# A change to a kernel

A Trainium2 kernel in Tile for eight cores. Each change is traced through the code before it is run; then its result is given, and at the end why.

## The inputs

From the reference program:

~~~python
kernel_name = 'mk_hybrid_d1_jaxref_r8_28cec6'
~~~

The reference program's inputs, by name, type and shape, before any split over the cores:

~~~text
L0_attn_a_x: bfloat16 [4, 512, 256]
L0_attn_a_w_y: bfloat16 [256, 256]
L0_attn_a_b_y: bfloat16 [256]
L0_attn_a_w_x: bfloat16 [256, 256]
L0_attn_a_b_x: bfloat16 [256]
L0_attn_a_conv_w: bfloat16 [4, 256]
L0_attn_a_conv_b: bfloat16 [256]
L0_attn_a_a_param: bfloat16 [256]
L0_attn_a_w_ig: bfloat16 [256, 256]
L0_attn_a_b_ig: bfloat16 [256]
L0_attn_a_w_ag: bfloat16 [256, 256]
L0_attn_a_b_ag: bfloat16 [256]
L0_attn_a_w_out: bfloat16 [256, 256]
L0_attn_a_b_out: bfloat16 [256]
L0_attn_b_wq: bfloat16 [256, 256]
L0_attn_b_wk: bfloat16 [256, 256]
L0_attn_b_wv: bfloat16 [256, 256]
L0_attn_b_tau: bfloat16 [1]
L0_attn_b_nu: bfloat16 [1]
L0_ffn_gate_w: bfloat16 [16, 256]
L0_ffn_w1: bfloat16 [16, 256, 176]
L0_ffn_w2: bfloat16 [16, 176, 256]
L0_ffn_sw1: bfloat16 [1, 256, 176]
L0_ffn_sw2: bfloat16 [1, 176, 256]
~~~

## The kernel

This version passes the check below. Lines that stand in the diff are not repeated here, as marked.

~~~python
from concourse import mybir, bass
from concourse.libnrt import (
    PhysicalAddress,
    get_dma_mask_from_physical,
    logical_to_physical_core_id,
    TRN2_NUM_CORES_PER_NODE as NODE,
)
from concourse.masks import make_identity
ACT = mybir.ActivationFunctionType
ALU = mybir.AluOpType
AX = mybir.AxisListType
F32 = mybir.dt.float32
BF = mybir.dt.bfloat16
ALL = [list(range(8))]
EPS = 1e-5
def input_shard_spec():
    return {
        "L0_attn_a_x": (("core_a", "core_b"), "hbm", None),
        "L0_attn_b_wq": ("hbm", None),
        "L0_attn_b_wk": ("hbm", None),
        "L0_attn_b_wv": ("hbm", None),
    }
_PHYS = {}
def _phys(node_id):
    if node_id not in _PHYS:
        _PHYS[node_id] = [logical_to_physical_core_id(l, node_id, trn_type="TRN2") for l in range(NODE)]
    return _PHYS[node_id]
def arms(tc):
    for arm in tc.SwitchCoreId([mybir.EngineType.Pool], n=2 * NODE):
        phys = _phys(arm.node_id_4 & 1)
        l = phys.index(arm.pa.phys)
        first = l - l % 8
        yield l % 8, arm.pa.phys, phys[first:first + 8]
def mask_of(src, dst, n, taken=0):
    free = get_dma_mask_from_physical(src, dst) & ~taken
    es = [e for e in range(16) if free >> e & 1][:n]
    assert len(es) == n
    return sum(1 << e for e in es)
def transfer(out, in_, dst, mask, sem):
    pa = PhysicalAddress.from_phys(dst)
    return bass.RemoteDMATransfer(
        dma_engine_mask=mask,
        srcs=[in_],
        dsts=[bass.Dst(out, rid=pa.rid, pnc=pa.pnc, write_sem=sem)],
    )
def kernel(tc, ins, outs):
    nc = tc.nc
    A = lambda n: ins["L0_attn_a_" + n]
    B = lambda n: ins["L0_attn_b_" + n]
    Fn = lambda n: ins["L0_ffn_" + n]
    out = outs[0]
    V, S, G, T = nc.vector, nc.scalar, nc.gpsimd, nc.tensor
    import contextlib
    with contextlib.ExitStack() as es:
        cst = es.enter_context(tc.sbuf_pool(name="cst", bufs=1))
        wk_ = es.enter_context(tc.sbuf_pool(name="wrk", bufs=2))
        ps = es.enter_context(tc.psum_pool(name="ps", bufs=2))
        def tl(shape, dt, name):
            return cst.tile(shape, dt, name=name)
        def big(name="big"):
            return ps.tile([128, 1024], F32, tag="big", name=name)
        def sm(name="sm"):
            return ps.tile([128, 512], F32, tag="sm", name=name)
        def smb(name="smb"):
# ... lines 65 to 106 stand in the diff
        for i, n in enumerate(["wq", "wk", "wv"]):
            nc.sync.dma_start(out=wqkv[:, i, :], in_=B(n)[:, :])
# ... lines 109 to 129 stand in the diff
        G.tensor_scalar(out=mrow[:, 0:3], in0=mrow[:, 0:3], scalar1=hm[0:5, 0:1], scalar2=None, op0=ALU.max)
# ... lines 131 to 257 stand in the diff
        with tc.collective(replica_groups=ALL, shared_outs=[h0[:]], sems=1, alternate_barrier_sems=True) as cc:
            for r, me, chip in arms(tc):
                cc.remote_dma_fused([transfer(h0[:], hsnd[:, r % 2], chip[r ^ 1], mask_of(me, chip[r ^ 1], 4), cc.sems[0].sem)])
# ... lines 261 to 269 stand in the diff
            V.tensor_scalar(out=wo2[:, c, :], in0=wo[:, c, :], scalar1=h0[:, c:c + 1], scalar2=None, op0=ALU.mult)
        x1 = tl([128, 2, 256], F32, "x1")
        po = [acc("po"), acc("po")]
        for b in range(2):
            T.matmul(out=po[b][:, 0:256], lhsT=ones[:], rhs=bo[:], start=True, stop=False)
            for c in range(2):
                T.matmul(out=po[b][:, 0:256], lhsT=hy[:, c, b * 128:(b + 1) * 128], rhs=wo[:, c, :], start=False, stop=False)
        prep_weights()
        for b in range(2):
# ... lines 279 to 288 stand in the diff
                    T.matmul(out=pg[:, b * 16:(b + 1) * 16], lhsT=xt[:, c, b * 128:(b + 1) * 128], rhs=gwT[:, c, :], start=c == 0, stop=c == 1)
            s = wk_.tile([128, 2, 16], F32, name="s")
            S.activation(out=s[:], in_=pg[:, 0:32].rearrange("p (b e) -> p b e", b=2), func=ACT.Tanh, scale=0.5)
            V.tensor_scalar(out=s[:], in0=s[:], scalar1=0.5, scalar2=0.5, op0=ALU.mult, op1=ALU.add)
            sv = s[:].rearrange("p b (g i j) -> p (b g) i j", i=2, j=2)
            mx = wk_.tile([128, 8, 2], F32, name="mx")
            mn = wk_.tile([128, 8, 2], F32, name="mn")
            V.tensor_tensor(out=mx[:], in0=sv[:, :, :, 0], in1=sv[:, :, :, 1], op=ALU.max)
            V.tensor_tensor(out=mn[:], in0=sv[:, :, :, 0], in1=sv[:, :, :, 1], op=ALU.min)
            gs = wk_.tile([128, 8], F32, name="gs")
            t2 = wk_.tile([128, 8], F32, name="t2")
            t3 = wk_.tile([128, 8], F32, name="t3")
            V.tensor_tensor(out=gs[:], in0=mx[:, :, 0], in1=mx[:, :, 1], op=ALU.max)
            V.tensor_tensor(out=t2[:], in0=mx[:, :, 0], in1=mx[:, :, 1], op=ALU.min)
            V.tensor_tensor(out=t3[:], in0=mn[:, :, 0], in1=mn[:, :, 1], op=ALU.max)
            V.tensor_tensor(out=t2[:], in0=t2[:], in1=t3[:], op=ALU.max)
            V.tensor_tensor(out=gs[:], in0=gs[:], in1=t2[:], op=ALU.add)
            gv = gs[:].rearrange("p (b i j) -> p b i j", b=2, i=2)
            m4 = wk_.tile([128, 2, 2], F32, name="m4")
            n4 = wk_.tile([128, 2, 2], F32, name="n4")
            V.tensor_tensor(out=m4[:], in0=gv[:, :, :, 0], in1=gv[:, :, :, 1], op=ALU.max)
            V.tensor_tensor(out=n4[:], in0=gv[:, :, :, 0], in1=gv[:, :, :, 1], op=ALU.min)
            th2 = wk_.tile([128, 2], F32, name="th2")
            th3 = wk_.tile([128, 2], F32, name="th3")
            V.tensor_tensor(out=th2[:], in0=m4[:, :, 0], in1=m4[:, :, 1], op=ALU.min)
            V.tensor_tensor(out=th3[:], in0=n4[:, :, 0], in1=n4[:, :, 1], op=ALU.max)
            V.tensor_tensor(out=th2[:], in0=th2[:], in1=th3[:], op=ALU.max)
            gm = wk_.tile([128, 2, 4], F32, name="gm")
            V.tensor_tensor(out=gm[:], in0=gs[:].rearrange("p (b g) -> p b g", b=2), in1=th2[:].unsqueeze(2).to_broadcast([128, 2, 4]), op=ALU.is_ge)
            V.tensor_tensor(out=s[:].rearrange("p b (g i) -> p (b g) i", g=4), in0=s[:].rearrange("p b (g i) -> p (b g) i", g=4),
                            in1=gm[:].rearrange("p b g -> p (b g)").unsqueeze(2).to_broadcast([128, 8, 4]), op=ALU.mult)
            m8 = wk_.tile([128, 2, 8], F32, name="m8")
            for b in range(2):
                V.max(out=m8[:, b, :], in_=s[:, b, :])
            dn = wk_.tile([128, 2], F32, name="dn")
            V.scalar_tensor_tensor(out=dn[:], in0=m8[:, :, 0], scalar=1e-20, in1=m8[:, :, 1], op0=ALU.add, op1=ALU.add)
            V.reciprocal(out=dn[:], in_=dn[:])
            cb = wk_.tile([128, 2, 16], BF, name="cb")
            for b in range(2):
                V.scalar_tensor_tensor(out=cbm[:, b, :], in0=s[:, b, :], scalar=m8[:, b, 1:2], in1=s[:, b, :], op0=ALU.is_ge, op1=ALU.mult)
                V.tensor_scalar(out=cb[:, b, :], in0=cbm[:, b, :], scalar1=dn[:, b:b + 1], scalar2=None, op0=ALU.mult)
            pcb = smb("pcb")
            for b in range(2):
# ... lines 332 to 365 stand in the diff
        xn3 = layernorm(x2, "ln2")
        xt3 = tl([128, 2, 256], BF, "xt3")
        transpose_x(xn3, xt3, 0)
        xa = tl([128, 2, 2, 256], BF, "xa")
        with tc.collective(replica_groups=ALL, shared_outs=[xa[:]], sems=1, alternate_barrier_sems=True) as cc:
            for r, me, chip in arms(tc):
                m1 = mask_of(me, chip[r ^ 1], 8)
                m2 = mask_of(me, me, 8, m1)
# ... lines 374 to 401 stand in the diff
        def scores(hd, kb, o):
            g, j = hd // 4, hd % 4
            T.matmul(out=o, lhsT=qkT[32 * j:32 * j + 32, 2 + g, kb * 128:(kb + 1) * 128], rhs=qkT[32 * j:32 * j + 32, g, kb * 128:512], start=True, stop=True)
        def pvmm(hd):
            for qb in range(4):
                for kb in range(qb + 1):
                    o = OFF[kb] + (qb - kb) * 128
                    T.matmul(out=pv[qb // 2][:, (qb % 2) * 256 + hd * 32:(qb % 2) * 256 + hd * 32 + 17], lhsT=pT[:, hd, o:o + 128], rhs=qkv[:, kb, 16 + hd, 0:17], start=kb == 0, stop=kb == qb)
        for j in range(4):
            p3 = sm("p3")
            for i in range(2):
                hd = j + 4 * i
                p1 = big("p1")
                scores(hd, 0, p1[:, 0:512])
                scores(hd, 1, p1[:, 512:896])
                scores(hd, 3, p1[:, 896:1024])
                scores(hd, 2, p3[:, i * 256:(i + 1) * 256])
                S.activation(out=pT[:, hd, 0:1024], in_=p1[:], func=ACT.Exp)
            for i in range(2):
                S.activation(out=pT[:, j + 4 * i, 1024:1280], in_=p3[:, i * 256:(i + 1) * 256], func=ACT.Exp)
            for i in range(2):
                hd = j + 4 * i
                for o in OFF:
                    V.tensor_tensor(out=pT[:, hd, o:o + 128], in0=pT[:, hd, o:o + 128], in1=tri[:], op=ALU.mult)
                pvmm(hd)
        att = tl([128, 4, 8, 16], BF, "att")
        rec = tl([128, 4, 8], F32, "rec")
        for i in range(2):
            pvv = pv[i][:].rearrange("p (q h d) -> p (q h) d", q=2, d=32)
            rr = rec[:, 2 * i:2 * i + 2, :].rearrange("p q h -> p (q h)")
            V.reciprocal(out=rr, in_=pvv[:, :, 16])
            V.tensor_scalar(out=rr, in0=rr, scalar1=tnf[:, 1:2], scalar2=None, op0=ALU.mult)
            V.tensor_tensor(out=att[:, 2 * i:2 * i + 2].rearrange("p q h d -> p (q h) d"), in0=pvv[:, :, 0:16], in1=rr.unsqueeze(2).to_broadcast([128, 16, 16]), op=ALU.mult)
        atr = tl([128, 2, 2, 128], BF, "atr")
        with tc.collective(replica_groups=ALL, shared_outs=[atr[:]], sems=1, alternate_barrier_sems=True) as cc:
            for r, me, chip in arms(tc):
                p = r % 2
                m1 = mask_of(me, chip[r ^ 1], 8)
                m2 = mask_of(me, me, 8, m1)
                src = lambda hf: att[:, 2 * hf:2 * hf + 2].rearrange("p q h d -> p q (h d)")
                cc.remote_dma_fused([transfer(atr[:, p], src(1 - p), chip[r ^ 1], m1, cc.sems[0].sem),
                                     transfer(atr[:, p], src(p), me, m2, cc.sems[0].sem)])
            cc.wait_inc(cc.sems[0], 16, acquire=[atr[:]])
        x3 = tl([128, 2, 256], F32, "x3")
        for b in range(2):
            V.tensor_tensor(out=x3[:, b, :].rearrange("p (s c) -> p s c", s=2), in0=x2[:, b, :].rearrange("p (s c) -> p s c", s=2), in1=atr[:, :, b, :], op=ALU.add)
        yo = tl([128, 2, 256], BF, "yo")
        moe(x3, "ln3", lambda b, p: V.tensor_tensor(out=yo[:, b, :], in0=p, in1=x3[:, b, :], op=ALU.add))
        with tc.collective(replica_groups=ALL, shared_outs=[fin[:]], sems=1, alternate_barrier_sems=True) as cc:
            for r, me, chip in arms(tc):
                cc.remote_dma_fused([transfer(fin[:, r], yo[:], chip[0], mask_of(me, chip[0], 16 if r < 4 else 8), cc.sems[0].sem)])
                if r == 0:
                    cc.wait_inc(cc.sems[0], 96, acquire=[fin[:]])
        ov = out[:, :, :].rearrange("b t d -> (b t) d").rearrange("(r k p) d -> p r k d", p=128, k=2)
        for i in range(2):
            (nc.sync if i == 0 else nc.scalar).dma_start(out=ov[:, 4 * i:4 * i + 4], in_=fin[:, 4 * i:4 * i + 4])
~~~

## The check

Each version is built for the chip and then run in the instruction-level simulator with its race detector on. The run must end, and the outputs must be finite and agree with the reference within bounds. A version can fail by a data race, a semaphore race, a deadlock, NaN or inf, wrong values, a read of memory that it has not written, or a refusal by the build. The simulator fills memory that was never written with NaN and refuses most reads of bytes that still belong to an earlier tile. Tile gives a tile its slot at its first write; tiles of one tag take their slots in the order in which the code first writes them, while other ready work may be reordered; a deadlock over slots is found when the kernel is built.

## Change 1, to the kernel above

~~~diff
--- before.py
+++ after.py
@@ -65,42 +65,52 @@
             return ps.tile([128, 1024], BF, tag="sm", name=name)
         def acc(name="acc"):
             return ps.tile([128, 512], F32, tag="acc", name=name)
+        es.enter_context(tc.manual_schedule(engines={mybir.EngineType.Activation}))
+        V_ = lambda ap: ap.rearrange("p (q c) -> p c q", c=2)
         x0 = tl([128, 2, 256], BF, "x0")
         nc.sync.dma_start(out=x0[:], in_=A("x")[0].rearrange("(b p) d -> p b d", p=128))
         wx = tl([128, 2, 256], BF, "wx")
-        nc.scalar.dma_start(out=wx[:], in_=A("w_x")[:, :].rearrange("(c p) l -> p c l", p=128))
+        nc.scalar.dma_start(out=wx[:], in_=A("w_x")[:, :].rearrange("(p c) l -> p c l", c=2))
+        vecs = tl([128, 4, 2], BF, "vecs")
+        def ldvec(i, n):
+            nc.sync.dma_start(out=vecs[:, i, :], in_=A(n)[:].rearrange("(p c) -> p c", c=2))
+        ldvec(0, "a_param")
         cwb = tl([128, 4, 256], BF, "cwb")
         nc.scalar.dma_start(out=cwb[:], in_=A("conv_w")[:, :].partition_broadcast(128))
         wy = tl([128, 2, 256], BF, "wy")
-        nc.sync.dma_start(out=wy[:], in_=A("w_y")[:, :].rearrange("(c p) l -> p c l", p=128))
-        vecs = tl([128, 4, 2], BF, "vecs")
-        for i, n in enumerate(["a_param", "b_ag", "b_ig", "b_y"]):
-            nc.sync.dma_start(out=vecs[:, i, :], in_=A(n)[:].rearrange("(c p) -> p c", p=128))
-        wig = tl([128, 2, 256], BF, "wig")
-        wag = tl([128, 2, 256], BF, "wag")
-        nc.sync.dma_start(out=wag[:], in_=A("w_ag")[:, :].rearrange("(c p) l -> p c l", p=128))
-        nc.sync.dma_start(out=wig[:], in_=A("w_ig")[:, :].rearrange("(c p) l -> p c l", p=128))
+        nc.sync.dma_start(out=wy[:], in_=A("w_y")[:, :].rearrange("(p c) l -> p c l", c=2))
         cw4 = tl([4, 256], BF, "cw4")
         bxb = tl([4, 256], BF, "bxb")
         brow = tl([5, 256], BF, "brow")
-        nc.scalar.dma_start(out=cw4[:], in_=A("conv_w")[:, :])
-        nc.scalar.dma_start(out=bxb[:], in_=A("b_x")[:].partition_broadcast(4))
-        nc.scalar.dma_start(out=brow[4:5, :], in_=A("conv_b")[:].partition_broadcast(1))
+        nc.sync.dma_start(out=cw4[:], in_=A("conv_w")[:, :])
+        nc.sync.dma_start(out=bxb[:], in_=A("b_x")[:].partition_broadcast(4))
+        nc.sync.dma_start(out=brow[4:5, :], in_=A("conv_b")[:].partition_broadcast(1))
+        ldvec(3, "b_y")
+        ldvec(1, "b_ag")
+        ldvec(2, "b_ig")
+        wig = tl([128, 2, 256], BF, "wig")
+        wag = tl([128, 2, 256], BF, "wag")
+        nc.sync.dma_start(out=wag[:], in_=A("w_ag")[:, :].rearrange("(p c) l -> p c l", c=2))
+        nc.sync.dma_start(out=wig[:], in_=A("w_ig")[:, :].rearrange("(p c) l -> p c l", c=2))
         wo = tl([128, 2, 256], BF, "wo")
-        nc.sync.dma_start(out=wo[:], in_=A("w_out")[:, :].rearrange("(c p) l -> p c l", p=128))
+        nc.sync.dma_start(out=wo[:], in_=A("w_out")[:, :].rearrange("(p c) l -> p c l", c=2))
         bo = tl([1, 256], BF, "bo")
         nc.sync.dma_start(out=bo[:], in_=A("b_out")[:].partition_broadcast(1))
         gw = tl([16, 256], BF, "gw")
         nc.sync.dma_start(out=gw[:], in_=Fn("gate_w")[:, :])
-        w1 = tl([128, 2, 17 * 176], BF, "w1")
-        w1v = w1[:].rearrange("p c (e h) -> p c e h", h=176)
+        w1 = tl([128, 17, 2, 176], BF, "w1")
+        w1d = Fn("w1")
+        for q in range(4):
+            nc.sync.dma_start(out=w1[:, 4 * q:4 * q + 4], in_=w1d[4 * q:4 * q + 4].rearrange("e (p c) h -> p e c h", c=2))
+        nc.sync.dma_start(out=w1[:, 16], in_=Fn("sw1")[0].rearrange("(p c) h -> p c h", c=2))
         w2 = tl([128, 24, 256], BF, "w2")
-        w1d = Fn("w1")
-        for c in range(2):
-            nc.sync.dma_start(out=w1v[:, c, 0:16, :], in_=w1d[:, c * 128:(c + 1) * 128, :].rearrange("e p h -> p e h"))
-        nc.sync.dma_start(out=w1v[:, :, 16, :], in_=Fn("sw1")[0].rearrange("(c p) h -> p c h", p=128))
-        w2d = Fn("w2")[:, :, :].rearrange("e h d -> (e h) d")
-        nc.sync.dma_start(out=w2[:, 0:22, :], in_=w2d.rearrange("(c p) d -> p c d", p=128))
+        w2d = Fn("w2")
+        for q in range(2):
+            nc.sync.dma_start(out=w2[:, 8 * q:8 * q + 8, :], in_=w2d[8 * q:8 * q + 8, 0:128, :].rearrange("e p d -> p e d"))
+        for q in range(4):
+            nc.sync.dma_start(out=w2[32 * q:32 * q + 32, 16:20, :], in_=w2d[:, 128:160, :].rearrange("(i q) p d -> q p i d", q=4)[q])
+        for q in range(8):
+            nc.sync.dma_start(out=w2[16 * q:16 * q + 16, 20:22, :], in_=w2d[:, 160:176, :].rearrange("(i q) p d -> q p i d", q=8)[q])
         nc.sync.dma_start(out=w2[:, 22, :], in_=Fn("sw2")[0, 0:128, :])
         nc.sync.dma_start(out=w2[0:48, 23, :], in_=Fn("sw2")[0, 128:176, :])
         wqkv = tl([128, 3, 256], BF, "wqkv")
@@ -109,21 +119,24 @@
         tn = tl([128, 2], BF, "tn")
         nc.sync.dma_start(out=tn[:, 0:1], in_=B("tau")[:].partition_broadcast(128))
         nc.sync.dma_start(out=tn[:, 1:2], in_=B("nu")[:].partition_broadcast(128))
+        fin = tl([128, 8, 2, 256], BF, "fin")
+        nc.sync.dma_start(out=fin[:].rearrange("p r b d -> p r (b d)"), in_=A("x")[0].rearrange("(p b) d -> p (b d)", p=128).unsqueeze(1).to_broadcast([128, 8, 512]))
         S.preload_act_table_set("natural_log_exp_and_others")
+        ident = tl([128, 128], BF, "ident")
+        make_identity(nc, ident[:])
+        wrm = tl([128, 256], BF, "wrm")
+        V.memset(wrm[:], 0.0)
         hsrc = tl([128, 2], F32, "hsrc")
-        G.memset(hsrc[:, 0:1], 1.0)
-        G.memset(hsrc[:, 1:2], 0.0)
+        V.memset(hsrc[:, 0:1], 1.0)
+        V.memset(hsrc[:, 1:2], 0.0)
         hm = tl([128, 1], F32, "hm")
         with tc.collective(replica_groups=ALL, shared_outs=[hm[:]], sems=1, alternate_barrier_sems=True) as cc:
             for r, me, chip in arms(tc):
                 cc.remote_dma_fused([transfer(hm[:], hsrc[:, r % 2:r % 2 + 1], chip[r ^ 1], mask_of(me, chip[r ^ 1], 4), cc.sems[0].sem)])
             cc.wait_inc(cc.sems[0], 4, acquire=[hm[:]])
-        mh = tl([128, 1], F32, "mh")
-        G.memset(mh[:], -0.5)
-        ph = tl([128, 1], F32, "ph")
-        G.memset(ph[:], 0.5)
-        ident = tl([128, 128], BF, "ident")
-        make_identity(nc, ident[:])
+        pwm = big("pwm")
+        for i in range(14):
+            T.matmul(out=pwm[:, 0:256], lhsT=wrm[:, 0:128], rhs=wrm[:], start=True, stop=True)
         mrow = tl([5, 256], BF, "mrow")
         G.memset(mrow[:], 1.0)
         G.affine_select(out=mrow[:, 0:3], in_=mrow[:, 0:3], pattern=[[1, 3]], compare_op=ALU.is_ge, fill=0.0, base=-3, channel_multiplier=1)
@@ -131,127 +144,123 @@
         ones = tl([1, 128], BF, "ones")
         G.memset(ones[:], 1.0)
         G.tensor_tensor(out=brow[0:4, :], in0=cw4[:], in1=bxb[:], op=ALU.mult)
-        wk = tl([128, 2, 4, 256], BF, "wk")
-        for k in range(4):
-            G.tensor_tensor(out=wk[:, :, k, :], in0=wx[:], in1=cwb[:, k:k + 1, :].to_broadcast([128, 2, 256]), op=ALU.mult)
         h5 = tl([128, 1], F32, "h5")
-        G.tensor_scalar(out=h5[:], in0=hm[:], scalar1=-0.5, scalar2=0.5, op0=ALU.mult, op1=ALU.add)
+        G.tensor_scalar(out=h5[:], in0=hm[:], scalar1=-1.0, scalar2=1.0, op0=ALU.mult, op1=ALU.add)
         ap_ = vecs[:, 0, :]
         spa = tl([128, 2], F32, "spa")
         S.activation(out=spa[:], in_=ap_, func=ACT.Abs)
         S.activation(out=spa[:], in_=spa[:], func=ACT.Exp, scale=-1.0)
         S.activation(out=spa[:], in_=spa[:], func=ACT.Ln, bias=1.0)
+        wk = tl([128, 2, 4, 256], BF, "wk")
+        gwT = tl([128, 2, 16], BF, "gwT")
+        wT = tl([128, 2, 384], BF, "wT")
+        def prep_weights():
+            pg = smb("pg")
+            for c in range(2):
+                T.transpose(out=pg[:, c * 16:(c + 1) * 16], in_=V_(gw[:])[:, c], identity=ident[0:16, 0:16])
+            V.tensor_copy(out=gwT[:], in_=pg[:, 0:32].rearrange("p (c e) -> p c e", c=2))
+            pw = smb("pw")
+            for i in range(3):
+                for c in range(2):
+                    T.transpose(out=pw[:, c * 384 + i * 128:c * 384 + (i + 1) * 128], in_=V_(wqkv[:, i, :])[:, c], identity=ident[:])
+            V.tensor_copy(out=wT[:], in_=pw[:, 0:768].rearrange("p (c e) -> p c e", c=2))
+        def layernorm(xin, name):
+            st = wk_.tile([128, 2, 6], F32, name="st")
+            mv = wk_.tile([128, 2, 2], F32, name="mv")
+            rs = wk_.tile([128, 2], F32, name="rs")
+            xn = wk_.tile([128, 2, 256], BF, name="xn")
+            for b in range(2):
+                V.bn_stats(out=st[:, b, :], in_=xin[:, b, :])
+                V.bn_aggr(out=mv[:, b, :], in_=st[:, b, :])
+            S.activation(out=rs[:], in_=mv[:, :, 1], func=ACT.Ln, bias=epst[:])
+            S.activation(out=rs[:], in_=rs[:], func=ACT.Exp, scale=-0.5)
+            for b in range(2):
+                V.tensor_scalar(out=xn[:, b, :], in0=xin[:, b, :], scalar1=mv[:, b, 0:1], scalar2=rs[:, b:b + 1], op0=ALU.subtract, op1=ALU.mult)
+            return xn
+        epst = tl([128, 1], F32, "epst")
+        V.memset(epst[:], EPS)
+        one23 = tl([128, 1], F32, "one23")
+        V.memset(one23[:], 1.0 + 2.0 ** -23)
+        def transpose_x(xn, dst, off):
+            pt = smb("pt")
+            for b in range(2):
+                for c in range(2):
+                    T.transpose(out=pt[:, c * 256 + b * 128:c * 256 + (b + 1) * 128], in_=V_(xn[:, b, :])[:, c], identity=ident[:])
+            V.tensor_copy(out=dst[:, :, off:off + 256], in_=pt[:, 0:512].rearrange("p (c t) -> p c t", c=2))
+        xT = tl([128, 2, 260], BF, "xT")
+        xn = layernorm(x0, "ln0")
+        S.preload_act_table_set("gelu_and_others")
+        transpose_x(xn, xT, 3)
+        hal = tl([128, 2, 2, 3], BF, "hal")
+        V.memset(hal[:, 1], 0.0)
+        V.tensor_copy(out=hal[:, 0], in_=xT[:, :, 256:259])
+        hin = tl([128, 2, 3], BF, "hin")
+        with tc.collective(replica_groups=ALL, shared_outs=[hin[:]], sems=1, alternate_barrier_sems=True) as cc:
+            for r, me, chip in arms(tc):
+                cc.remote_dma_fused([transfer(hin[:], hal[:, r % 2], chip[r ^ 1], mask_of(me, chip[r ^ 1], 4), cc.sems[0].sem)])
+            cc.wait_inc(cc.sems[0], 4, acquire=[hin[:]])
+        for k in (3, 2, 1, 0):
+            V.tensor_tensor(out=wk[:, :, k, :], in0=wx[:], in1=cwb[:, k:k + 1, :].to_broadcast([128, 2, 256]), op=ALU.mult)
+        V.tensor_copy(out=xT[:, :, 0:3], in_=hin[:])
         spm = tl([128, 2], F32, "spm")
         V.tensor_scalar(out=spm[:], in0=ap_, scalar1=0.0, scalar2=None, op0=ALU.max)
         c2 = tl([128, 2], F32, "c2")
         V.tensor_tensor(out=c2[:], in0=spa[:], in1=spm[:], op=ALU.add)
         V.tensor_scalar(out=c2[:], in0=c2[:], scalar1=-4.0, scalar2=None, op0=ALU.mult)
         hb = tl([128, 2, 2], F32, "hb")
-        V.tensor_scalar(out=hb[:], in0=vecs[:, 1:3, :], scalar1=0.5, scalar2=None, op0=ALU.mult)
+        V.tensor_scalar(out=hb[:, 0], in0=vecs[:, 1, :], scalar1=0.5, scalar2=None, op0=ALU.mult)
+        V.tensor_scalar(out=hb[:, 1], in0=vecs[:, 2, :], scalar1=-1.0, scalar2=None, op0=ALU.mult)
         byf = tl([128, 2], F32, "byf")
         V.tensor_copy(out=byf[:], in_=vecs[:, 3, :])
-        S.preload_act_table_set("exp_and_others")
-        tnf = tl([128, 2], F32, "tnf")
-        V.tensor_copy(out=tnf[:], in_=tn[:])
-        ntau = tl([128, 1], F32, "ntau")
-        V.tensor_scalar(out=ntau[:], in0=tnf[:, 0:1], scalar1=-1.0, scalar2=None, op0=ALU.mult)
-        V.tensor_tensor(out=ntau[:], in0=ntau[:], in1=tnf[:, 0:1], op=ALU.min)
-        sel = tl([16, 2816], BF, "sel")
-        G.memset(sel[:], 1.0)
-        G.affine_select(out=sel[:], in_=sel[:], pattern=[[1, 2816]], compare_op=ALU.is_ge, fill=0.0, base=0, channel_multiplier=-176)
-        G.affine_select(out=sel[:], in_=sel[:], pattern=[[-1, 2816]], compare_op=ALU.is_ge, fill=0.0, base=175, channel_multiplier=176)
-        tri = tl([128, 128], BF, "tri")
-        G.memset(tri[:], 1.0)
-        G.affine_select(out=tri[:], in_=tri[:], pattern=[[1, 128]], compare_op=ALU.is_ge, fill=0.0, base=0, channel_multiplier=-1)
-        gwT = tl([128, 2, 16], BF, "gwT")
-        wT = tl([128, 2, 384], BF, "wT")
-        def prep_weights():
-            pg = smb("pg")
+        py = sm("py")
+        for m in range(2):
             for c in range(2):
-                T.transpose(out=pg[:, c * 16:(c + 1) * 16], in_=gw[:, c * 128:(c + 1) * 128], identity=ident[0:16, 0:16])
-            V.tensor_copy(out=gwT[:], in_=pg[:, 0:32].rearrange("p (c e) -> p c e", c=2))
-            pw = smb("pw")
-            for i in range(3):
+                T.matmul(out=py[:, m * 256:(m + 1) * 256], lhsT=V_(wy[:, c, :])[:, m], rhs=xT[:, c, 3:259], start=c == 0, stop=c == 1)
+        pc = big("pc")
+        for m in range(2):
+            for k in (3, 2, 1, 0):
                 for c in range(2):
-                    T.transpose(out=pw[:, c * 384 + i * 128:c * 384 + (i + 1) * 128], in_=wqkv[:, i, c * 128:(c + 1) * 128], identity=ident[:])
-            V.tensor_copy(out=wT[:], in_=pw[:, 0:768].rearrange("p (c e) -> p c e", c=2))
-        def layernorm(xin, name):
-            st = wk_.tile([128, 2, 6], F32, name="st")
-            mv = wk_.tile([128, 2, 2], F32, name="mv")
-            rs = wk_.tile([128, 2], F32, name="rs")
-            xn = wk_.tile([128, 2, 256], BF, name="xn")
-            for b in range(2):
-                V.bn_stats(out=st[:, b, :], in_=xin[:, b, :])
-                V.bn_aggr(out=mv[:, b, :], in_=st[:, b, :])
-            V.tensor_scalar(out=rs[:], in0=mv[:, :, 1], scalar1=EPS, scalar2=None, op0=ALU.add)
-            G.tensor_tensor(out=rs[:], in0=rs[:], in1=mh[:, 0:1].to_broadcast([128, 2]), op=ALU.pow)
-            for b in range(2):
-                V.tensor_scalar(out=xn[:, b, :], in0=xin[:, b, :], scalar1=mv[:, b, 0:1], scalar2=rs[:, b:b + 1], op0=ALU.subtract, op1=ALU.mult)
-            return xn
-        def transpose_x(xn, dst, off):
-            pt = smb("pt")
-            for b in range(2):
-                for c in range(2):
-                    T.transpose(out=pt[:, c * 256 + b * 128:c * 256 + (b + 1) * 128], in_=xn[:, b, c * 128:(c + 1) * 128], identity=ident[:])
-            V.tensor_copy(out=dst[:, :, off:off + 256], in_=pt[:, 0:512].rearrange("p (c t) -> p c t", c=2))
-        fin = tl([128, 8, 2, 256], BF, "fin")
-        G.memset(fin[:], 0.0)
-        xT = tl([128, 2, 260], BF, "xT")
-        xn = layernorm(x0, "ln0")
-        transpose_x(xn, xT, 3)
-        hal = tl([128, 2, 2, 3], BF, "hal")
-        G.memset(hal[:, 1], 0.0)
-        V.tensor_copy(out=hal[:, 0], in_=xT[:, :, 256:259])
-        hin = tl([128, 2, 3], BF, "hin")
-        with tc.collective(replica_groups=ALL, shared_outs=[hin[:]], sems=1, alternate_barrier_sems=True) as cc:
-            for r, me, chip in arms(tc):
-                cc.remote_dma_fused([transfer(hin[:], hal[:, r % 2], chip[r ^ 1], mask_of(me, chip[r ^ 1], 4), cc.sems[0].sem)])
-            cc.wait_inc(cc.sems[0], 4, acquire=[hin[:]])
-        V.tensor_copy(out=xT[:, :, 0:3], in_=hin[:])
-        py = sm("py")
-        for m in range(2):
-            for c in range(2):
-                T.matmul(out=py[:, m * 256:(m + 1) * 256], lhsT=wy[:, c, m * 128:(m + 1) * 128], rhs=xT[:, c, 3:259], start=c == 0, stop=c == 1)
-        pc = big("pc")
-        for m in range(2):
-            for k in range(4):
-                for c in range(2):
-                    T.matmul(out=pc[:, m * 512:m * 512 + 256], lhsT=wk[:, c, k, m * 128:(m + 1) * 128], rhs=xT[:, c, k:k + 256], start=(k == 0 and c == 0), stop=False)
-            T.matmul(out=pc[:, m * 512:m * 512 + 256], lhsT=brow[:, m * 128:(m + 1) * 128], rhs=mrow[:], start=False, stop=True)
+                    T.matmul(out=pc[:, m * 512:m * 512 + 256], lhsT=V_(wk[:, c, k, :])[:, m], rhs=xT[:, c, k:k + 256], start=(k == 3 and c == 0), stop=False)
+            T.matmul(out=pc[:, m * 512:m * 512 + 256], lhsT=V_(brow[:])[:, m], rhs=mrow[:], start=False, stop=True)
+        yg = tl([128, 2, 256], BF, "yg")
+        for m in range(2):
+            S.activation(out=yg[:, m, :], in_=py[:, m * 256:(m + 1) * 256], func=ACT.Gelu, bias=byf[:, m:m + 1])
         cv = tl([128, 2, 256], BF, "cv")
-        V.tensor_copy(out=cv[:], in_=pc[:].rearrange("p (m t) -> p m t", m=2)[:, :, 0:256])
+        for m in range(2):
+            V.tensor_copy(out=cv[:, m], in_=pc[:, m * 512:m * 512 + 256])
         pa = big("pa")
-        th = tl([128, 2, 2, 256], F32, "th")
+        th = tl([128, 2, 256], F32, "th")
+        ex = tl([128, 2, 256], F32, "ex")
         for g, w in ((0, wag), (1, wig)):
             for m in range(2):
                 for c in range(2):
-                    T.matmul(out=pa[:, g * 512 + m * 256:g * 512 + (m + 1) * 256], lhsT=w[:, c, m * 128:(m + 1) * 128], rhs=cv[:, c, :], start=c == 0, stop=c == 1)
+                    T.matmul(out=pa[:, g * 512 + m * 256:g * 512 + (m + 1) * 256], lhsT=V_(w[:, c, :])[:, m], rhs=cv[:, c, :], start=c == 0, stop=c == 1)
         a = tl([128, 2, 256], F32, "a")
         a2 = tl([128, 2, 256], F32, "a2")
         mu = tl([128, 2, 256], F32, "mu")
         for m in range(2):
-            S.activation(out=th[:, 0, m, :], in_=pa[:, m * 256:(m + 1) * 256], func=ACT.Tanh, bias=hb[:, 0, m:m + 1], scale=0.5)
-            S.activation(out=a[:, m, :], in_=th[:, 0, m, :], func=ACT.Exp, bias=c2[:, m:m + 1], scale=c2[:, m:m + 1])
+            S.activation(out=th[:, m, :], in_=pa[:, m * 256:(m + 1) * 256], func=ACT.Tanh, bias=hb[:, 0, m:m + 1], scale=0.5)
+        S.preload_act_table_set("natural_log_exp_and_others")
+        for m in range(2):
+            S.activation(out=a[:, m, :], in_=th[:, m, :], func=ACT.Exp, bias=c2[:, m:m + 1], scale=c2[:, m:m + 1])
             V.tensor_tensor(out=a2[:, m, :], in0=a[:, m, :], in1=a[:, m, :], op=ALU.mult)
-            V.tensor_scalar(out=a2[:, m, :], in0=a2[:, m, :], scalar1=-0.25, scalar2=0.25, op0=ALU.mult, op1=ALU.add)
-            V.tensor_scalar(out=a2[:, m, :], in0=a2[:, m, :], scalar1=0.0, scalar2=None, op0=ALU.max)
-            G.tensor_tensor(out=mu[:, m, :], in0=a2[:, m, :], in1=ph[:, 0:1].to_broadcast([128, 256]), op=ALU.pow)
-        for m in range(2):
-            S.activation(out=th[:, 1, m, :], in_=pa[:, 512 + m * 256:512 + (m + 1) * 256], func=ACT.Tanh, bias=hb[:, 1, m:m + 1], scale=0.5)
-        yg = tl([128, 2, 256], BF, "yg")
-        for m in range(2):
-            S.activation(out=yg[:, m, :], in_=py[:, m * 256:(m + 1) * 256], func=ACT.Gelu, bias=byf[:, m:m + 1])
+        for m in range(2):
+            S.activation(out=ex[:, m, :], in_=pa[:, 512 + m * 256:512 + (m + 1) * 256], func=ACT.Exp, bias=hb[:, 1, m:m + 1], scale=-1.0)
+        S.activation(out=mu[:], in_=a2[:], func=ACT.Ln, bias=one23[:], scale=-1.0)
+        S.activation(out=mu[:], in_=mu[:], func=ACT.Exp, scale=0.5)
         nx = tl([128, 2, 256], F32, "nx")
         hh = tl([128, 2, 256], F32, "hh")
         ca = tl([128, 2, 256], F32, "ca")
         z256 = tl([128, 256], F32, "z256")
-        G.memset(z256[:], 0.0)
+        V.memset(z256[:], 0.0)
         hsnd = tl([128, 2, 2], F32, "hsnd")
-        G.memset(hsnd[:, 1], 0.0)
+        V.memset(hsnd[:, 1], 0.0)
+        V.tensor_scalar(out=ex[:], in0=ex[:], scalar1=1.0, scalar2=1e38, op0=ALU.add, op1=ALU.min)
+        V.reciprocal(out=ex[:], in_=ex[:])
+        V.tensor_tensor(out=nx[:], in0=ex[:], in1=cv[:], op=ALU.mult)
         V.tensor_scalar(out=mu[:, :, 0], in0=mu[:, :, 0], scalar1=h5[:, 0:1], scalar2=None, op0=ALU.max)
-        V.scalar_tensor_tensor(out=nx[:], in0=th[:, 1], scalar=1.0, in1=cv[:], op0=ALU.add, op1=ALU.mult)
-        V.tensor_tensor(out=nx[:], in0=nx[:], in1=mu[:], op=ALU.mult)
-        for m in range(2):
+        for m in range(2):
+            V.tensor_tensor(out=nx[:, m], in0=nx[:, m], in1=mu[:, m], op=ALU.mult)
             V.tensor_tensor_scan(out=hh[:, m, :], data0=a[:, m, :], data1=nx[:, m, :], initial=0.0, op0=ALU.mult, op1=ALU.add)
         V.tensor_copy(out=hsnd[:, 0], in_=hh[:, :, 255])
         h0 = tl([128, 2], F32, "h0")
@@ -261,9 +270,9 @@
             cc.wait_inc(cc.sems[0], 4, acquire=[h0[:]])
         hy = tl([128, 2, 256], BF, "hy")
         cy = tl([128, 2, 256], BF, "cy")
+        for m in range(2):
+            V.tensor_tensor_scan(out=ca[:, m, :], data0=a[:, m, :], data1=z256[:], initial=1.0, op0=ALU.mult, op1=ALU.add)
         V.tensor_tensor(out=hy[:], in0=hh[:], in1=yg[:], op=ALU.mult)
-        for m in range(2):
-            V.tensor_tensor_scan(out=ca[:, m, :], data0=a[:, m, :], data1=z256[:], initial=1.0, op0=ALU.mult, op1=ALU.add)
         V.tensor_tensor(out=cy[:], in0=ca[:], in1=yg[:], op=ALU.mult)
         wo2 = tl([128, 2, 256], BF, "wo2")
         for c in range(2):
@@ -279,10 +288,38 @@
             for c in range(2):
                 T.matmul(out=po[b][:, 0:256], lhsT=cy[:, c, b * 128:(b + 1) * 128], rhs=wo2[:, c, :], start=False, stop=c == 1)
             V.tensor_tensor(out=x1[:, b, :], in0=po[b][:, 0:256], in1=x0[:, b, :], op=ALU.add)
+        tnf = tl([128, 2], F32, "tnf")
+        V.tensor_copy(out=tnf[:], in_=tn[:])
+        ntau = tl([128, 1], F32, "ntau")
+        V.tensor_scalar(out=ntau[:], in0=tnf[:, 0:1], scalar1=-1.0, scalar2=None, op0=ALU.mult)
+        V.tensor_tensor(out=ntau[:], in0=ntau[:], in1=tnf[:, 0:1], op=ALU.min)
+        sel = tl([16, 128], BF, "sel")
+        G.memset(sel[:], 0.0)
+        sv_ = sel[:].rearrange("e (q s) -> e q s", q=4)
+        for ap, pat in ((sv_[:, :, 0:16], [[0, 4], [1, 16]]), (sv_[:, :, 16:20], [[1, 4], [4, 4]]),
+                        (sv_[:, :, 20:24].rearrange("e q (i t) -> e q i t", t=2), [[2, 4], [8, 2], [1, 2]])):
+            G.affine_select(out=ap, in_=ap, pattern=pat, compare_op=ALU.not_equal, fill=1.0, base=0, channel_multiplier=-1)
+        MASKS = [[e] * 32 for e in range(16)] + [[16 + i] * 32 for i in range(4)] + [[20 + 2 * i] * 16 + [21 + 2 * i] * 16 for i in range(2)]
+        tri = tl([128, 128], BF, "tri")
+        G.memset(tri[:], 1.0)
+        G.affine_select(out=tri[:], in_=tri[:], pattern=[[1, 128]], compare_op=ALU.is_ge, fill=0.0, base=0, channel_multiplier=-1)
+        qkv = tl([128, 4, 24, 32], BF, "qkv")
+        G.memset(qkv[:, :, :, 17:32], 0.0)
+        G.memset(qkv[:, :, 8:24, 16], 1.0)
+        V.tensor_copy(out=qkv[:, :, 0:8, 16], in_=ntau[:, 0:1].unsqueeze(2).to_broadcast([128, 4, 8]))
+        def w1chunk(ch, c):
+            if ch < 16:
+                return w1[:, ch, c, 0:128]
+            if ch < 20:
+                return w1[:, 4 * (ch - 16):4 * (ch - 16) + 4, c, 128:160]
+            if ch < 22:
+                return w1[:, 8 * (ch - 20):8 * (ch - 20) + 8, c, 160:176]
+            return w1[:, 16, c, 0:128] if ch == 22 else w1[:, 16, c, 128:176]
         def moe(xin, name, emit):
             xn = layernorm(xin, name)
             xt = wk_.tile([128, 2, 256], BF, name="xt")
             transpose_x(xn, xt, 0)
+            S.preload_act_table_set("silu_and_others")
             pg = sm("pgate")
             for b in range(2):
                 for c in range(2):
@@ -332,34 +369,40 @@
                 T.transpose(out=pcb[0:16, b * 128:(b + 1) * 128], in_=cb[:, b, :], identity=ident[:])
             cT = wk_.tile([16, 256], BF, name="cT")
             V.tensor_copy(out=cT[:], in_=pcb[0:16, 0:256])
-            ac = [acc("ac0"), acc("ac1")]
-            hid = hidt
+            pct = sm("pct")
+            T.matmul(out=pct[:, 0:256], lhsT=sel[:], rhs=cT[:], start=True, stop=True)
+            ct = wk_.tile([128, 256], BF, name="ct")
+            V.tensor_copy(out=ct[:], in_=pct[:, 0:256])
+            hid, cbb = hidt, cbt
             for q in range(6):
                 pw = big("pw1")
                 for j in range(4):
-                    ch = q * 4 + j
+                    ch = ORD[q * 4 + j]
                     n = 48 if ch == 23 else 128
                     for c in range(2):
-                        T.matmul(out=pw[0:n, j * 256:(j + 1) * 256], lhsT=w1[:, c, ch * 128:ch * 128 + n], rhs=xt[:, c, :], start=c == 0, stop=c == 1)
-                if q < 5:
+                        T.matmul(out=pw[0:n, j * 256:(j + 1) * 256], lhsT=w1chunk(ch, c), rhs=xt[:, c, :], start=c == 0, stop=c == 1)
+                if q > 0:
                     S.activation(out=hid[:, q * 4:q * 4 + 4, :], in_=pw[:].rearrange("p (j t) -> p j t", j=4), func=ACT.Silu)
                 else:
-                    S.activation(out=hid[:, 20:23, :], in_=pw[:, 0:768].rearrange("p (j t) -> p j t", j=3), func=ACT.Silu)
-                    S.activation(out=hid[0:48, 23, :], in_=pw[0:48, 768:1024], func=ACT.Silu)
-                for jj in range(2):
-                    ch = q * 4 + jj * 2
-                    if ch < 22:
-                        pb = sm("pb")
-                        for j in range(2):
-                            T.matmul(out=pb[:, j * 256:(j + 1) * 256], lhsT=sel[:, (ch + j) * 128:(ch + j + 1) * 128], rhs=cT[:], start=True, stop=True)
-                        V.tensor_tensor(out=hid[:, ch:ch + 2, :], in0=hid[:, ch:ch + 2, :], in1=pb[:].rearrange("p (j t) -> p j t", j=2), op=ALU.mult)
-                    for j in range(2):
-                        n = 48 if ch + j == 23 else 128
-                        for b in range(2):
-                            T.matmul(out=ac[b][:, 0:256], lhsT=hid[0:n, ch + j, b * 128:(b + 1) * 128], rhs=w2[0:n, ch + j, :], start=ch + j == 0, stop=ch + j == 23)
+                    S.activation(out=hid[0:48, 0, :], in_=pw[0:48, 0:256], func=ACT.Silu)
+                    S.activation(out=hid[:, 1:4, :], in_=pw[:, 256:1024].rearrange("p (j t) -> p j t", j=3), func=ACT.Silu)
+            S.preload_act_table_set("natural_log_exp_and_others")
+            ac = [acc("ac0"), acc("ac1")]
+            for q in range(6):
+                lo = 2 if q == 0 else q * 4
+                for k in range(lo, q * 4 + 4):
+                    V.stream_shuffle(out=cbb[:, k, :].bitcast(F32), in_=ct[:].bitcast(F32), mask=MASKS[ORD[k]])
+                V.tensor_tensor(out=hid[:, lo:q * 4 + 4, :], in0=hid[:, lo:q * 4 + 4, :], in1=cbb[:, lo:q * 4 + 4, :], op=ALU.mult)
+                for k in range(q * 4, q * 4 + 4):
+                    ch = ORD[k]
+                    n = 48 if ch == 23 else 128
+                    for b in range(2):
+                        T.matmul(out=ac[b][:, 0:256], lhsT=hid[0:n, k, b * 128:(b + 1) * 128], rhs=w2[0:n, ch, :], start=k == 0, stop=k == 23)
             for b in range(2):
                 emit(b, ac[b][:, 0:256])
+        ORD = [23, 22] + list(range(22))
         cbm = tl([128, 2, 16], F32, "cbm")
+        cbt = tl([128, 24, 256], BF, "cbt")
         hidt = tl([128, 24, 256], BF, "hidt")
         x2 = tl([128, 2, 256], F32, "x2")
         moe(x1, "ln1", lambda b, p: V.tensor_tensor(out=x2[:, b, :], in0=p, in1=x1[:, b, :], op=ALU.add))
@@ -374,28 +417,32 @@
                 cc.remote_dma_fused([transfer(xa[:, r % 2], xt3[:], chip[r ^ 1], m1, cc.sems[0].sem),
                                      transfer(xa[:, r % 2], xt3[:], me, m2, cc.sems[0].sem)])
             cc.wait_inc(cc.sems[0], 16, acquire=[xa[:]])
-        qkv = tl([128, 4, 24, 32], BF, "qkv")
-        G.memset(qkv[:], 0.0)
-        V.tensor_copy(out=qkv[:, :, 0:8, 16], in_=ntau[:, 0:1].unsqueeze(2).to_broadcast([128, 4, 8]))
-        G.memset(qkv[:, :, 8:24, 16], 1.0)
         qkT = tl([128, 4, 512], BF, "qkT")
-        for tb in range(4):
-            pq = sm("pq")
-            for c in range(2):
-                T.matmul(out=pq[:, 0:384], lhsT=xa[:, tb // 2, c, (tb % 2) * 128:(tb % 2 + 1) * 128], rhs=wT[:, c, :], start=c == 0, stop=c == 1)
-            sq = wk_.tile([128, 384], F32, name="sq")
-            S.activation(out=sq[:], in_=pq[:, 0:384], func=ACT.Square)
-            ss = wk_.tile([128, 24], F32, name="ss")
-            V.tensor_reduce(out=ss[:], in_=sq[:].rearrange("p (h d) -> p h d", d=16), axis=AX.X, op=ALU.add)
-            G.tensor_tensor(out=ss[:], in0=ss[:], in1=ph[:, 0:1].to_broadcast([128, 24]), op=ALU.pow)
+        for hf in range(2):
+            pq = big("pq")
+            for tb in range(2):
+                for c in range(2):
+                    T.matmul(out=pq[:, tb * 512:tb * 512 + 384], lhsT=xa[:, hf, c, tb * 128:(tb + 1) * 128], rhs=wT[:, c, :], start=c == 0, stop=c == 1)
+            pqv = pq[:].rearrange("p (t x) -> p t x", t=2)[:, :, 0:384]
+            sq = wk_.tile([128, 2, 384], F32, name="sq")
+            S.activation(out=sq[:], in_=pqv, func=ACT.Square)
+            ss = wk_.tile([128, 48], F32, name="ss")
+            V.tensor_reduce(out=ss[:], in_=sq[:].rearrange("p t (h d) -> p (t h) d", d=16), axis=AX.X, op=ALU.add)
+            V.tensor_scalar(out=ss[:], in0=ss[:], scalar1=2.0 ** -63, scalar2=None, op0=ALU.max)
+            S.activation(out=ss[:], in_=ss[:], func=ACT.Ln)
+            S.activation(out=ss[:], in_=ss[:], func=ACT.Exp, scale=0.5)
             V.tensor_scalar(out=ss[:], in0=ss[:], scalar1=1e-8, scalar2=None, op0=ALU.add)
             V.reciprocal(out=ss[:], in_=ss[:])
-            V.tensor_scalar(out=ss[:, 0:8], in0=ss[:, 0:8], scalar1=tnf[:, 0:1], scalar2=None, op0=ALU.mult)
-            V.tensor_tensor(out=qkv[:, tb, :, 0:16], in0=pq[:, 0:384].rearrange("p (h d) -> p h d", d=16), in1=ss[:].unsqueeze(2).to_broadcast([128, 24, 16]), op=ALU.mult)
-            pt = smb("ptq")
-            for g in range(4):
-                T.transpose(out=pt[:, g * 128:(g + 1) * 128], in_=qkv[:, tb, g * 4:(g + 1) * 4, :].rearrange("p h d -> p (h d)"), identity=ident[:])
-            V.tensor_copy(out=qkT[:, :, tb * 128:(tb + 1) * 128], in_=pt[:, 0:512].rearrange("p (g t) -> p g t", g=4))
+            ssv = ss[:].rearrange("p (t h) -> p t h", t=2)
+            V.tensor_scalar(out=ssv[:, :, 0:8], in0=ssv[:, :, 0:8], scalar1=tnf[:, 0:1], scalar2=None, op0=ALU.mult)
+            for tb in range(2):
+                V.tensor_tensor(out=qkv[:, 2 * hf + tb, :, 0:16], in0=pqv[:, tb, :].rearrange("p (h d) -> p h d", d=16), in1=ssv[:, tb].unsqueeze(2).to_broadcast([128, 24, 16]), op=ALU.mult)
+            for t_ in range(2):
+                tb = 2 * hf + t_
+                pt = smb("ptq")
+                for g in range(4):
+                    T.transpose(out=pt[:, g * 128:(g + 1) * 128], in_=qkv[:, tb, g * 4:(g + 1) * 4, :].rearrange("p h d -> p (h d)"), identity=ident[:])
+                V.tensor_copy(out=qkT[:, :, tb * 128:(tb + 1) * 128], in_=pt[:, 0:512].rearrange("p (g t) -> p g t", g=4))
         OFF = [0, 512, 1024, 896]
         pT = tl([128, 8, 1280], BF, "pT")
         pv = [acc("pv0"), acc("pv1")]
~~~

### Trace

1. Hunks, in order.
 - Setup: `manual_schedule` for Activation; `V_` view; input DMAs go from "(c p)" to "(p c)"; `w1` becomes [128,17,2,176]; `w2` is loaded by pieces.
 - Middle: `fin` filled by DMA of x instead of a memset; `ident` moved; `wrm`, `pwm` (tag "big") with 14 matmuls; `mh`, `ph` dropped; `h5` rescaled.
 - Recurrence: layernorm by Ln/Exp; `wk` on Vector with k in order 3..0; gates by Tanh and by Exp plus reciprocal; `th` halved, `ex`, `one23` new; scan order changed.
 - moe: `sel` becomes [16,128]; `MASKS`, `ORD`, `w1chunk`, `pct`, `ct`, `cbt` new; two loops of 6 in place of one.
 - Attention: `qkv` initialised by parts; loop over `hf` with `pq` now tag "big".

2. Is the feature permutation used everywhere? "(p c)" puts feature 2p+c at partition p, slot c. `V_` is "p (q c) -> p c q", so `V_(xn[:, b, :])[:, c]` transposes columns 2q+c onto partition q. `wx`, `wy`, `wag`, `wig`, `wo`, `w1`, `vecs` all use c=2 the same way. Outputs `V_(wk[:, c, k, :])[:, m]` give channel 2q+m on partition q, and `V_(brow[:])[:, m]` the same bias. `cwb` is indexed by the full l, and so is `wx` on its last axis. `gwT` and `wT` transpose with `V_`. Output columns of `wo` and `w2` stay natural, matching x0 and x1. Consistent.

3. Conv accumulation: k runs 3,2,1,0; `start=(k == 3 and c == 0)` is the first trip, the last is the `brow` matmul with stop=True. m=0 and m=1 are 512 fp32 apart, so separate banks. k=3 reads xT columns 3:259, k=0 reads 0:256, which needs `hin` copied in columns 0:3; that copy is written before. Column 259 is never read.

4. Recurrence arithmetic. Before: mu = sqrt(0.25(1-a2)), nx = (tanh+1)·cv·mu. Now mu = exp(0.5·Ln(1+2^-23-a2)) and nx = cv·mu/(1+exp(-x-b)). `hb[:, 1]` is -b and scale is -1.0, so the sigmoid is right; the factors 2 and 0.5 cancel. `h5` becomes 1-hm, matching mu's doubled scale. Can Ln see a non-positive input? c2 ≤ 0 and th ≥ -1, so the exponent is ≤ 0, a ≤ 1, and the argument is at least 2^-23. On the chip the Trainium skill's activation page gives Exp an error of up to 165 ULP, so a value a few ULP above 1 is conceivable only for an exponent extremely near 0; ordinary gates are not there. On the chip an infinite `ex` would be cut by `op1=ALU.min` at 1e38. Small risk kept.

5. Every name before use: `epst` and `one23` are set by `V.memset` before layernorm is called. `ORD`, `cbm`, `cbt`, `hidt` are assigned after `def moe` but before `moe(x1, ...)`. `tnf` and `ntau` come before `qkv[:, :, 0:8, 16]`. `mh`, `ph` and `w1v`: the printed remaining lines use none of them.

6. `w2` coverage. Chunks 0–15: two DMAs of 8 experts, rows 0:128. Chunks 16–19: `"(i q) p d -> q p i d", q=4` puts expert 4i+q, rows 128:160, at partitions 32q.., slot 16+i. `w1chunk(16+i)` takes experts 4i..4i+3, columns 128:160, so output partition 32q+h is expert 4i+q. Chunks 20–21: expert 8i+q at partitions 16q, and `w1chunk` takes experts 8i..8i+7, columns 160:176. Match. Chunk 23 is written and read on 48 partitions only.

7. `sel` and shuffle. Row 32q+s of `ct`: s<16 gives expert s; s=16+j gives q+4j from [[1,4],[4,4]]; s=20+2i+t gives 2q+8i+t from [[2,4],[8,2],[1,2]]. `not_equal` with fill 1.0 writes one where the index equals the partition. Masks within a quadrant: 16+i yields expert 4i+q; 20+2i and 21+2i yield experts 8i+2q and 8i+2q+1 on 16 partitions each, the positions 16(2q+t). Columns 24–31 are zero by the memset. Right.

8. Is the F32 bitcast of bf16 pairs safe in `stream_shuffle`? A pair (0.5, 0) has fp32 bits 0x00003F00, a subnormal. The shuffle is described as a permute, though the Trainium skill does not say whether it preserves subnormals. A pass-through does no arithmetic; this stays as a modest doubt.

9. moe loops. q=0: ORD 23, 22, 0, 1. `hid[0:48, 0, :]` and `hid[:, 1:4, :]` are written; n=48 confines the K rows of slot 0. Second loop: lo=2 at q=0, slots 2,3 only, so the unscaled shared expert and the unwritten rows 48–127 are not multiplied. q=3: slots 12–15, ORD 10–13. q=5: slots 20–23, ORD 18–21; masks end at index 21 of 22. start at k=0, stop at k=23. `ac0` and `ac1` are separate banks, so interleaving b is harmless under the zero-region rule. In `pw` two groups share a bank, but each finishes before the next start.

10. Operands. `w1chunk` may return [128,4,32] as lhsT: the later dims are element steps in one partition, 128 columns in total, which the SBUF page's operand form allows. The builder's shape test is not visible; n=128 agrees by product. Strided lhsT by `V_` is legal likewise. All Pool ops touch SBUF only; PSUM is read by Vector and Scalar only, one PSUM tensor input each.

11. PSUM: big 2×2 banks, sm 2×1, acc 2×1, total 8, unchanged. `pwm` is never read; its last access is the 14th matmul, so its slot frees for `pa`. `pct` follows `pcb` in tag sm and is copied out. `pq` takes two big tiles, each read by Square and the Vector multiplies before `p1` needs them. tb=0 at columns 0–383 and tb=1 at 512–895 keep to their own banks.

12. Does fixed Activation order deadlock? Program order on Activation: Abs/Exp/Ln, layernorm, Gelu, Tanh, Exp, Ln, Exp, then moe. Each reads what earlier code writes; no Activation instruction precedes the writer of its input. In moe all six Silu groups precede the second loop, and two "big" slots rotate with Silu as the releaser. `py` is released by Gelu before `pw` needs an sm slot. No cycle.

13. `qkv` coverage: columns 17:32 all heads, column 16 for heads 0–7 and 8–23, columns 0:16 by the multiply for all four tb. Complete. `ss` is floored at 2^-63 before Ln, so no log of zero; exp(0.5·ln) is the square root.

14. `fin`: source [128,512] broadcast to [128,8,512], the whole tile. Remote writes come under `shared_outs=[fin[:]]`, and the DMA is an earlier local write to the same tile. Core 0 overwrites all eight r; waits of 96 are unchanged. Other cores now hold x instead of zeros; earlier zeros there passed, so those outputs carry no result.

15. Space: `cbt` adds 12 KiB, old `sel` (5.5 KiB) goes; largest tiles are pT 20, w1, w2, hidt, cbt about 12 each. The sum stays far from 208 KiB.

16. No fault was reached. Remaining doubts: the subnormal pairs in the shuffle and the 3-D lhsT. The riskiest new access is the shuffled weight read, which the index match in `MASKS` against `sel` closes. Forecast: the version passes.

Verdict before the run: it passes the check (chance of passing: 83 in 100).

### Result

The version was refused by the build.

~~~text
AssertionError: matmul: the stationary operand (lhsT) lowers to [[5984, 128], [352, 4], [1, 32]], which must be a [K, M] pattern with exactly one free dimension (got 3 dims including the partition dim); slice or rearrange lhsT so its free dims merge (the compiler back end: "RHS AP can only have one free dimension")
~~~

## Trying a fix

Step 10 of the trace came on the refused form, leaving the builder's shape test open. `[5984, 128]` is `w1`'s row, 17*2*176 elements; `[352, 4]`, `[1, 32]` belong to the branch `ch < 20`. Branch `ch < 22` has the same slip. Both need tails packed side by side; copies keep the new loads.

~~~diff
--- before.py
+++ after.py
@@ -308,11 +308,13 @@
         G.memset(qkv[:, :, 8:24, 16], 1.0)
         V.tensor_copy(out=qkv[:, :, 0:8, 16], in_=ntau[:, 0:1].unsqueeze(2).to_broadcast([128, 4, 8]))
+        w1t = tl([128, 2, 768], BF, "w1t")
+        for c in range(2):
+            G.tensor_copy(out=w1t[:, c, 0:512].rearrange("p (e h) -> p e h", h=32), in_=w1[:, 0:16, c, 128:160])
+            G.tensor_copy(out=w1t[:, c, 512:768].rearrange("p (e h) -> p e h", h=16), in_=w1[:, 0:16, c, 160:176])
         def w1chunk(ch, c):
             if ch < 16:
                 return w1[:, ch, c, 0:128]
-            if ch < 20:
-                return w1[:, 4 * (ch - 16):4 * (ch - 16) + 4, c, 128:160]
             if ch < 22:
-                return w1[:, 8 * (ch - 20):8 * (ch - 20) + 8, c, 160:176]
+                return w1t[:, c, (ch - 16) * 128:(ch - 15) * 128]
             return w1[:, 16, c, 0:128] if ch == 22 else w1[:, 16, c, 128:176]
         def moe(xin, name, emit):
~~~

Chunk 16+i now reads `w1t` columns 128i onward, experts 4i to 4i+3 with 32 columns each; chunk 20+i reads 512+128i onward, experts 8i to 8i+7 with 16 each. Each slice has one free dimension and matches the rows of `w2`. `w1t` adds 3 KiB per partition, and the four Pool copies stay in SBUF. The build stopped early, so a later refusal, at the shuffle for instance, may still be hidden; a pass is likelier. Chance of passing: 80 in 100.

The patched version passed the check.

The pass confirms that one free dimension per `lhsT` clears the build, and shows the hidden refusal that the forecast feared to be absent; the patched version was not run on a chip. The patch cures the fault. It gives up 3 KiB per partition and makes the matmuls of chunks 16 to 21 wait for the Pool copies that write their columns, four copies in all. Loading the tails by DMA straight into `w1t` was another place to mend.

## Why change 1 failed

The stationary operand of a plain matmul (no `perf_mode=DoubleRow`) may have one free dimension, so its later [step, count] pairs have to merge: the outer step must equal the inner step times the inner count. Here 32·1 is not 352. The rule comes from the build's message.

The kernel before the change kept it by slicing a flat row, `w1[:, c, ch * 128:ch * 128 + n]`, one contiguous run for every chunk.

On a chip. The build refuses this version, so no program exists and nothing reaches a chip.

The trace in hindsight. Step 10 had the failing operand in hand and closed it with the general operand form of the SBUF page and with "n=128 agrees by product". That page gives the general encoding of an operand. The builder asks more of a matmul's `lhsT`, and the element count says nothing about whether its free dimensions merge.

Writing out the pairs of that slice would have shown a free pattern that stays two-dimensional. The strided `V_` operands, which the step rightly calls legal, keep a single free dimension of step 2; only its "likewise" misleads. Step 16 listed the 3-D `lhsT` as a remaining doubt, then ranked it below the shuffle.

The subnormal pairs of step 8 are also in the patched version, which met the check; on the chip that is not run.

To carry over. When a re-layout makes a matmul's lhsT gather columns from several blocks, write out its [step, count] pairs and check that the free dims merge into one; the right number of columns is not enough.
